# A change to a kernel

A Trainium2 kernel in Tile for eight cores. Each change is traced through the code before it is run; then its result is given, and at the end why.

## The inputs

From the reference program:

~~~python
kernel_name = 'mk_decoder_preln_d1_seqx_r8_05e152'
~~~

The reference program's inputs, by name, type and shape, before any split over the cores:

~~~text
x: bfloat16 [32, 128, 128]
ctx_1024: bfloat16 [32, 128, 128]
L0_attn_w_qkv: bfloat16 [384, 128]
L0_attn_w_out: bfloat16 [128, 128]
L0_xattn_Wq: bfloat16 [128, 128]
L0_xattn_bq: bfloat16 [128]
L0_xattn_Wk: bfloat16 [128, 128]
L0_xattn_bk: bfloat16 [128]
L0_xattn_Wv: bfloat16 [128, 128]
L0_xattn_bv: bfloat16 [128]
L0_xattn_Wo: bfloat16 [128, 128]
L0_xattn_bo: bfloat16 [128]
L0_ffn_gate_w: bfloat16 [128, 8]
L0_ffn_w1: bfloat16 [8, 128, 512]
L0_ffn_w2: bfloat16 [8, 512, 128]
~~~

## The kernel

This version passes the check below.

~~~python
import contextlib
import numpy as np
import ml_dtypes
import concourse.bass as bass
from concourse import mybir
F32 = mybir.dt.float32
BF = mybir.dt.bfloat16
I32 = mybir.dt.int32
U32 = mybir.dt.uint32
AF = mybir.ActivationFunctionType
ALU = mybir.AluOpType
AX = mybir.AxisListType
ET = mybir.EngineType
NEG = -1.0e30
SCALE = float(1.0 / np.sqrt(8.0))
EPS = 1e-5
REC_LO, REC_HI = 1.0e-25, 1.0e25
def input_shard_spec():
    s = (("core_a", "core_b", "hbm"), None, None)
    return {"x": s, "ctx_1024": s}
def _constants():
    i = np.arange(128)
    ident = np.eye(128, dtype=np.float32)
    j = np.arange(128)
    perm = np.zeros((128, 128), np.float32)
    perm[8 * (j // 8) + (j % 8 + 4) % 8, j] = 1.0
    qq = np.arange(32)[:, None]
    ko = np.arange(64)[None, :]
    d = qq + 32 - ko
    self_gen = np.where((d >= 0) & (d < 32), 0.0, NEG)
    self_first = np.where((d >= 0) & (d < 32) & (ko >= 32), 0.0, NEG)
    w = 15 - d
    cross_gen = np.where((w >= 0) & (w < 16), 0.0, NEG)
    cross_first = np.where((w >= 0) & (w < 16) & (w <= qq), 0.0, NEG)
    def rows(m, r0=0):
        z = np.zeros((128, m.shape[1]), np.float32)
        z[r0:r0 + m.shape[0]] = m
        return z
    mk = [np.tile(np.concatenate([first, gen, gen, gen], axis=1), (4, 1))
          for gen, first in ((self_gen, self_first), (cross_gen, cross_first))]
    e32r = np.tile(np.eye(32), (4, 1))
    vmask = ((i % 32) // 8)[:, None] == np.arange(4)[None, :]
    vm = np.repeat(vmask[:, :, None], 128, axis=2).astype(np.float32).reshape(128, 512)
    ow = np.zeros((128, 160), np.float32)
    ow[:, 32:] = 1.0
    cba = [ident, perm, mk[0], e32r, vm, mk[1], ow]
    inv = 1.0 / 10000.0 ** (np.arange(0, 8, 2, dtype=np.float64) / 8)
    ang = np.arange(128)[None, :] * inv[(i % 4)][:, None]
    sgn = np.where(i % 8 < 4, -1.0, 1.0)[:, None]
    t, j = np.arange(128)[:, None], np.arange(32)[None, :]
    m_self = np.where(j >= 31 - t, 0.0, NEG)
    m_cross = np.where(j[:, :16] <= t, 0.0, NEG)
    iota = np.tile(np.arange(8, dtype=np.float64), (128, 1))
    cf = np.concatenate([np.cos(ang), np.sin(ang) * sgn, iota, m_self, m_cross], axis=1).astype(np.float32)
    bf = ml_dtypes.bfloat16
    return np.concatenate(cba, axis=1).astype(bf), cf
def kernel(tc, ins, outs):
    nc = tc.nc
    cba_np, cf_np = _constants()
    cba_d = nc.inline_tensor(cba_np.view(np.uint8), name="cba").bitcast(BF)
    cf_d = nc.inline_tensor(cf_np, name="cf")
    V, S, T, G = nc.vector, nc.scalar, nc.tensor, nc.gpsimd
    with tc.sbuf_pool(name="sb", bufs=1) as sb, tc.sbuf_pool(name="wk", bufs=3) as wk, \
            tc.sbuf_pool(name="fb", bufs=1) as fb, tc.tile_pool(name="dr", bufs=1, space=bass.MemoryType.DRAM) as dr, \
            tc.psum_pool(name="pX", bufs=1) as pX, tc.psum_pool(name="pS", bufs=2) as pS, \
            tc.psum_pool(name="pM", bufs=3) as pM:
        x = sb.tile([128, 2, 2, 128], BF, name="x")
        wn = sb.tile([128, 8, 128], BF, name="wn")
        cba = sb.tile([128, cba_np.shape[1]], BF, name="cbat")
        cf = sb.tile([128, 312], F32, name="cft")
        ctx = sb.tile([128, 2, 2, 128], BF, name="ctx")
        def load_tokens(eng, t, p, src):
            eng.dma_start(out=t[:, p].rearrange("m q c -> m (q c)"),
                          in_=src[2 * p:2 * p + 2].flatten().rearrange("(m f) -> m f", f=256))
        load_tokens(nc.sync, x, 0, ins["x"])
        load_tokens(nc.sync, x, 1, ins["x"])
        nc.scalar.dma_start(out=wn[:, 0:3, :], in_=ins["L0_attn_w_qkv"].rearrange("(g p) c -> p g c", p=128))
        nc.sync.dma_start(out=cba[:, 0:544], in_=cba_d[:, 0:544])
        nc.sync.dma_start(out=cf[:], in_=cf_d[:, :])
        nc.scalar.dma_start(out=cba[:, 544:], in_=cba_d[:, 544:])
        for p in range(2):
            load_tokens(nc.sync, ctx, p, ins["ctx_1024"])
        for k, nm in enumerate(["L0_attn_w_out", "L0_xattn_Wq", "L0_xattn_Wk", "L0_xattn_Wv", "L0_xattn_Wo"]):
            nc.sync.dma_start(out=wn[:, 3 + k, :], in_=ins[nm][:, :])
        bqk = sb.tile([128, 2], BF, name="bqk")
        nc.sync.dma_start(out=bqk[:, 0:1], in_=ins["L0_xattn_bq"].rearrange("(c o) -> c o", o=1))
        nc.sync.dma_start(out=bqk[:, 1:2], in_=ins["L0_xattn_bk"].rearrange("(c o) -> c o", o=1))
        bvo = sb.tile([128, 4, 128], BF, name="bvo")
        V.memset(bvo[:], 0.0)
        nc.sync.dma_start(out=bvo[0:1, 0, :], in_=ins["L0_xattn_bv"].rearrange("(o c) -> o c", o=1))
        nc.sync.dma_start(out=bvo[0:1, 1, :], in_=ins["L0_xattn_bo"].rearrange("(o c) -> o c", o=1))
        nc.sync.dma_start(out=bvo[0:1, 2, :], in_=ins["L0_xattn_bq"].rearrange("(o c) -> o c", o=1))
        nc.sync.dma_start(out=bvo[0:1, 3, :], in_=ins["L0_xattn_bk"].rearrange("(o c) -> o c", o=1))
        gw = sb.tile([128, 8], BF, name="gw")
        nc.sync.dma_start(out=gw[:], in_=ins["L0_ffn_gate_w"][:, :])
        w1 = sb.tile([128, 8, 512], BF, name="w1")
        w2 = sb.tile([128, 8, 512], BF, name="w2")
        for e0 in range(0, 8, 2):
            nc.sync.dma_start(out=w1[:, e0:e0 + 2, :], in_=ins["L0_ffn_w1"][e0:e0 + 2].rearrange("e c f -> c e f"))
            nc.sync.dma_start(out=w2[:, e0:e0 + 2, :].rearrange("p e (k c) -> p e k c", k=4),
                              in_=ins["L0_ffn_w2"][e0:e0 + 2].rearrange("e (p k) c -> p e k c", k=4))
        def splitter(t):
            o = [0]
            def take(n):
                a = t[:, o[0]:o[0] + n]
                o[0] += n
                return a
            return take
        take = splitter(cba)
        ident, perm = take(128), take(128)
        mk_self = take(256)
        e32 = take(32)
        vm = take(512).rearrange("p (v t) -> p v t", v=4)
        mk_cross = take(256)
        ow = take(160)
        cosT, sinT, iota = cf[:, 0:128], cf[:, 128:256], cf[:, 256:264]
        masks = {32: cf[:, 264:296], 16: cf[:, 296:312]}
        base_e = sb.tile([128, 512], F32, name="base_e")
        mhalf = sb.tile([128, 2], F32, name="mhalf")
        G.memset(mhalf[:], -0.5)
        G.memset(base_e[:], float(np.e))
        bqkf = sb.tile([128, 2], F32, name="bqkf")
        wT = sb.tile([128, 10, 128], BF, name="wT")
        xnT = sb.tile([128, 4, 160], BF, name="xnT")
        xnTs = sb.tile([128, 4, 160], BF, name="xnTs")
        ctxT = sb.tile([128, 4, 160], BF, name="ctxT")
        QKs = sb.tile([128, 4, 2, 160], BF, name="QKs")
        Ks = QKs[:, :, 1, :]
        Kc = sb.tile([128, 4, 160], BF, name="Kc")
        zf = sb.tile([128, 512], BF, name="zf")
        V.memset(zf[:], 0.0)
        for t in (xnTs, QKs[:, :, 1, :], ctxT, Kc):
            V.memset(t[:, :, 0:32], 0.0)
        dep = mybir.DependencyInfo(mybir.DependencyClass.NoSync, mybir.DependencyReason.DATA)
        rstd = [None]
        def behind_rstd(i):
            tc.add_manual_dep(i.ins, rstd[0].ins.name, dep, reason='Pool order')
        Vflat = [sb.tile([128, 2304], BF, name=n) for n in ("Vws", "Vwc")]
        Vws, Vwc = (t[:].rearrange("p (c h a d) -> p c h a d", c=8, h=16, a=2) for t in Vflat)
        def window_consts(k, eng):
            t = (Vws, Vwc)[k]
            i = eng.memset(Vflat[k][:].bitcast(F32), 0.0)
            if eng is G:
                behind_rstd(i)
        window_consts(0, V)
        def window_ones(k):
            t = (Vws, Vwc)[k]
            for a in range(2):
                behind_rstd(G.memset(t[64 * a:64 * a + 64, :, :, a, 8:9], 1.0))
        xfT = sb.tile([128, 2, 256], BF, name="xfT")
        cw = sb.tile([128, 4, 8], F32, name="cw")
        gate_tiles = [(sb.tile([128, 2], F32, name="t%d" % p), sb.tile([128, 2, 2, 8], F32, name="eq%d" % p))
                      for p in range(2)]
        xo = sb.tile([128, 2, 256], BF, name="xo")
        acc = sb.tile([128, 2, 2, 128], F32, name="acc")
        every = sb.tile([128, 2, 8, 256], BF, name="every")
        recs = sb.tile([128, 4, 16, 2], F32, name="recs")
        bad = sb.tile([128, 4, 32], BF, name="bad")
        scr = dr.tile([8, 160, 256], BF, name="scr")
        xres = pX.tile([128, 2, 2, 128], F32, name="xres")
        def wt(shape, dtype, name, bufs=None):
            return wk.tile(shape, dtype, name=name) if bufs is None else wk.tile(shape, dtype, name=name, bufs=bufs)
        def st():
            return pS.tile([128, 2, 512], F32, name="S", tag="S")
        def mt():
            return pM.tile([128, 512], F32, name="m", tag="m")
        def mtb():
            return pM.tile([128, 1024], BF, name="mb", tag="m")
        last_exp = [None]
        def evac(eng, out, in_):
            if eng is S:
                S.copy(out=out, in_=in_)
            else:
                V.tensor_copy(out=out, in_=in_)
        def norm_T(src, eng, out):
            s6 = wt([128, 2, 6], F32, name="s6")
            mv = wt([128, 2, 2], F32, name="mv")
            rs = wt([128, 2], F32, name="rs")
            xn = wt([128, 2, 128], BF, name="xn")
            for q in range(2):
                V.bn_stats(out=s6[:, q, :], in_=src[:, q, :])
            for q in range(2):
                V.bn_aggr(out=mv[:, q, :], in_=s6[:, q, :])
            V.tensor_scalar(out=rs[:], in0=mv[:, :, 1], scalar1=EPS, scalar2=None, op0=ALU.add)
            rstd[0] = G.tensor_tensor(out=rs[:], in0=rs[:], in1=mhalf[:], op=ALU.pow)
            yield
            for q in range(2):
                V.tensor_scalar(out=xn[:, q, :], in0=src[:, q, :], scalar1=mv[:, q, 0:1], scalar2=rs[:, q:q + 1],
                                op0=ALU.subtract, op1=ALU.mult)
            px = mtb()
            for q in range(2):
                T.transpose(px[:, 128 * q:128 * q + 128], xn[:, q, :], ident)
            evac(eng, out, px[:, 0:256] if len(out.shape) == 2 else
                 px[:, 0:256].rearrange("c (q b t) -> c b t q", q=2, b=2))
        def by_time(t, p):
            return t[:, 2 * p:2 * p + 2, 32:160].rearrange("c b (t q) -> c b t q", q=2)
        def s_tile(mk, g):
            S2 = st()
            S2v = S2[:].rearrange("p j (b c x) -> p j c b x", b=2, c=2)
            for c in range(2):
                for j in range(2):
                    R = slice(64 * g + 32 * j, 64 * g + 32 * j + 32)
                    T.matmul(S2v[:, j, c].rearrange("p b (v q) -> p b v q", v=4), lhsT=mk[R, 128 * c:128 * c + 128],
                             rhs=e32[R].unsqueeze(1).unsqueeze(1).to_broadcast([32, 2, 4, 32]),
                             start=(c == 0), stop=False, skip_group_check=True)
            return S2
        def project(p, OT, wo, bias):
            OTv = OT[:].rearrange("d (m q) -> d q m", q=2)
            for q in range(2):
                if bias is not None:
                    T.matmul(xres[:, p, q, :], lhsT=ow[:, 32:160], rhs=bias, start=False, stop=False, skip_group_check=True)
                T.matmul(xres[:, p, q, :], lhsT=OTv[:, q, :], rhs=wo, start=False, stop=True, skip_group_check=True)
        def guard(kind):
            r = recs[:, kind].rearrange("p h a -> p (h a)")
            low = wt([128, 32], BF, name="low")
            V.tensor_scalar(out=low[:], in0=r, scalar1=REC_LO, scalar2=None, op0=ALU.is_lt)
            V.scalar_tensor_tensor(out=bad[:, kind, :], in0=r, scalar=REC_HI, in1=low[:], op0=ALU.is_gt, op1=ALU.max)
        def attention(p, Q, K, Vw, mk, kind, wo, bias, evac_eng):
            P = wt([128, 4, 2, 2, 4, 32], BF, name="P", bufs=2)
            Ss = [s_tile(mk, g) for g in range(2)]
            for bb in range(2):
                for g in range(2):
                    S2 = Ss[g]
                    S2v = S2[:].rearrange("p j (b c v q) -> p j b c v q", b=2, c=2, v=4)
                    for qb in range(4):
                        for j in range(2):
                            R = slice(64 * g + 32 * j, 64 * g + 32 * j + 32)
                            a, c = qb // 2, qb % 2
                            T.matmul(S2v[64 * a:64 * a + 64, j, bb, c], lhsT=K[R, 2 * p + bb, 32 * qb:32 * qb + 64],
                                     rhs=Q[R, bb, :, 32 * qb:32 * qb + 32], start=False, stop=True,
                                     skip_group_check=True)
                for g in range(2):
                    last_exp[0] = S.activation(
                        out=P[:, 2 * g:2 * g + 2, bb].rearrange("p j c v q -> p j (c v q)"),
                        in_=Ss[g][:, :, 256 * bb:256 * bb + 256], func=AF.Exp, scale=SCALE)
            yield
            On = wt([128, 2, 128], BF, name="On")
            Om = mt()
            O = Om[:, 0:288].rearrange("p (h a d) -> p h a d", a=2, d=9)
            for h in range(16):
                r, v = h // 4, h % 4
                for bb in range(2):
                    for c in range(2):
                        j = 2 * bb + c
                        T.matmul(O[32 * j:32 * j + 32, h], lhsT=P[:, r, bb, c, v, :], rhs=Vw[:, 4 * p + j, h],
                                 start=True, stop=True, skip_group_check=True)
            rec = recs[:, kind]
            V.reciprocal(out=rec, in_=O[:, :, :, 8])
            if kind == 3:
                guard(kind)
            V.tensor_tensor(out=On[:].rearrange("p a (h d) -> p h a d", d=8), in0=O[:, :, :, 0:8],
                            in1=rec.unsqueeze(3).to_broadcast([128, 16, 2, 8]), op=ALU.mult)
            if kind != 3:
                guard(kind)
            yield "on%d" % kind
            ps = mtb()
            for a in range(2):
                T.transpose(ps[:, 128 * a:128 * a + 128], On[:, a, :], ident)
            OT = wt([128, 256], BF, name="OT")
            evac(evac_eng, OT[:].rearrange("p (b a x) -> p a b x", b=2, a=2), ps[:, 0:256].rearrange("p (a b x) -> p a b x", a=2, b=2))
            project(p, OT, wo, bias)
            yield
        def vwin(p, src, w, bias, Vw):
            pv = mt()
            for bb in range(2):
                for c in range(2):
                    o = pv[:, (2 * bb + c) * 128:(2 * bb + c) * 128 + 128]
                    T.matmul(o, lhsT=src[:, 2 * p + bb, 32 * c:32 * c + 128], rhs=w,
                             start=True, stop=bias is None, skip_group_check=True)
                    if bias is not None:
                        T.matmul(o, lhsT=ow[:, 32 * c:32 * c + 128], rhs=bias, start=False, stop=True, skip_group_check=True)
            for a in range(2):
                S.copy(out=Vw[64 * a:64 * a + 64, 4 * p:4 * p + 4, :, a, 0:8],
                       in_=pv[64 * a:64 * a + 64].rearrange("p (c h d) -> p c h d", c=4, d=8))
        def init_xres():
            T.matmul(xres[:].rearrange("m p q c -> m (p q c)"), lhsT=ident, rhs=x[:].rearrange("m p q c -> m (p q c)"),
                     start=True, stop=False, skip_group_check=True)
        def mask_q(Q, bb, qr):
            V.tensor_tensor(out=Q[:, bb], in0=vm, in1=qr.unsqueeze(1).to_broadcast([128, 4, 128]), op=ALU.mult)
        def self_attn(p):
            yield from norm_T(x[:, p], S, by_time(xnTs, p))
            yield
            pq = st()
            B = slice(2 * p, 2 * p + 2)
            for j, k in enumerate((0, 1, 2, 3)):
                T.matmul(pq[:, j // 2, (j % 2) * 256:(j % 2) * 256 + 256], lhsT=wT[:, k, :], rhs=xnTs[:, B, 32:160],
                         start=True, stop=True)
            yield
            Q = wt([128, 2, 4, 128], BF, name="Q", bufs=2)
            for bb in range(2):
                t1 = wt([128, 2, 128], BF, name="t1")
                t2 = wt([128, 2, 128], BF, name="t2")
                for j, (t, cs) in enumerate(((t1, cosT), (t2, sinT))):
                    V.tensor_tensor(out=t[:], in0=pq[:, j, :].rearrange("p (k b t) -> p b k t", k=2, b=2)[:, bb],
                                    in1=cs.unsqueeze(1).to_broadcast([128, 2, 128]), op=ALU.mult)
                V.tensor_tensor(out=QKs[:, 2 * p + bb, :, 32:160], in0=t1[:], in1=t2[:], op=ALU.add)
                mask_q(Q, bb, QKs[:, 2 * p + bb, 0, 32:160])
            vwin(p, xnTs, wT[:, 4, :], None, Vws)
            yield
            yield from attention(p, Q, Ks, Vws, mk_self, p, wT[:, 5, :], None, S)
        def cross_attn(p, evac_eng):
            yield from norm_T(xres[:, p], evac_eng, by_time(xnT, p))
            yield
            pq = mt()
            B = slice(2 * p, 2 * p + 2)
            T.matmul(pq[:, 0:256], lhsT=wT[:, 6, :], rhs=xnT[:, B, 32:160], start=True, stop=True)
            yield
            qr = wt([128, 2, 128], BF, name="qr")
            S.activation(out=qr[:], in_=pq[:, 0:256].rearrange("p (b t) -> p b t", b=2), func=AF.Identity,
                         bias=bqkf[:, 0:1], scale=1.0)
            Q = wt([128, 2, 4, 128], BF, name="Q", bufs=2)
            for bb in range(2):
                mask_q(Q, bb, qr[:, bb, :])
            yield
            yield from attention(p, Q, Kc, Vwc, mk_cross, 2 + p, wT[:, 9, :], bvo[:, 1, :], evac_eng)
        def gate_top2(p):
            pg = mt()
            t, eq = gate_tiles[p]
            m8 = wt([128, 2, 8], F32, name="m8")
            ix = wt([128, 2, 8], U32, name="ix")
            df = wt([128, 2], F32, name="df")
            for q in range(2):
                T.matmul(pg[:, q * 8:q * 8 + 8], lhsT=xfT[:, p, q * 128:q * 128 + 128], rhs=gw[:], start=True, stop=True)
            for q in range(2):
                V.max(out=m8[:, q, :], in_=pg[:, q * 8:q * 8 + 8])
            V.tensor_tensor(out=df[:], in0=m8[:, :, 1], in1=m8[:, :, 0], op=ALU.subtract)
            for q in range(2):
                V.max_index(out=ix[:, q, :], in_max=m8[:, q, :], in_values=pg[:, q * 8:q * 8 + 8])
            V.tensor_tensor(out=eq[:], in0=iota.unsqueeze(1).unsqueeze(1).to_broadcast([128, 2, 2, 8]),
                            in1=ix[:, :, 0:2].unsqueeze(3).to_broadcast([128, 2, 2, 8]), op=ALU.is_equal)
            G.tensor_tensor(out=t[:], in0=base_e[:, 0:2], in1=df[:], op=ALU.pow)
        def gate_weights(p):
            t, eq = gate_tiles[p]
            s1 = wt([128, 2], F32, name="s1")
            c12 = wt([128, 2, 2], F32, name="c12")
            u = wt([128, 2, 2, 8], F32, name="u")
            V.tensor_scalar(out=s1[:], in0=t[:], scalar1=1.0, scalar2=None, op0=ALU.add)
            V.reciprocal(out=c12[:, :, 0], in_=s1[:])
            V.tensor_tensor(out=c12[:, :, 1], in0=t[:], in1=c12[:, :, 0], op=ALU.mult)
            V.tensor_tensor(out=u[:], in0=eq[:], in1=c12[:].unsqueeze(3).to_broadcast([128, 2, 2, 8]), op=ALU.mult)
            V.tensor_tensor(out=cw[:, 2 * p:2 * p + 2, :], in0=u[:, :, 0], in1=u[:, :, 1], op=ALU.add)
        def ffn_in(p, eng):
            yield from norm_T(xres[:, p], eng, xfT[:, p, :])
            yield "xf" if p == 0 else None
            gate_top2(p)
            yield
            V.tensor_copy(out=acc[:, p], in_=xres[:, p])
            gate_weights(p)
            yield
        def layer(p, last=S):
            yield from self_attn(p)
            yield from cross_attn(p, last)
            yield from ffn_in(p, last)
        def qkv_weights():
            pw = mtb()
            for k, (s, idm) in enumerate([(0, ident), (1, ident), (0, perm), (1, perm), (2, ident)]):
                T.transpose(pw[:, k * 128:k * 128 + 128], wn[:, s, :], idm)
            S.copy(out=wT[:, 0:5, :].rearrange("p k c -> p (k c)"), in_=pw[:, 0:640])
        def rest_of_weights():
            pw2 = mtb()
            for k in range(5):
                T.transpose(pw2[:, k * 128:k * 128 + 128], wn[:, 3 + k, :], ident)
            S.copy(out=wT[:, 5:10, :].rearrange("p k c -> p (k c)"), in_=pw2[:, 0:640])
        def context_kv(p):
            pc = mtb()
            for q in range(2):
                T.transpose(pc[:, q * 128:q * 128 + 128], ctx[:, p, q, :], ident)
            S.copy(out=by_time(ctxT, p), in_=pc[:, 0:256].rearrange("c (q b t) -> c b t q", q=2, b=2))
            yield
            B = slice(2 * p, 2 * p + 2)
            pk = mt()
            T.matmul(pk[:, 0:256], lhsT=wT[:, 7, :], rhs=ctxT[:, B, 32:160], start=True, stop=True)
            S.activation(out=Kc[:, B, 32:160], in_=pk[:, 0:256].rearrange("p (b t) -> p b t", b=2), func=AF.Identity,
                         bias=bqkf[:, 1:2], scale=1.0)
            vwin(p, ctxT, wT[:, 8, :], bvo[:, 0, :], Vwc)
            yield
        ready = set()
        def step(*gens):
            for g in gens:
                if g in ready:
                    continue
                if next(g, None) in ("xf", "on3"):
                    ready.add(g)
        def finish_gens(*gens):
            for g in gens:
                for _ in g:
                    pass
        steps = [(p, e) for p in range(2) for e in range(8)]
        Hs, hTs = {}, {}
        def up(i, H=None, ks=range(4)):
            p, e = steps[i]
            if H is None:
                H = st()
            Hs[i] = H
            Hv = H[:].rearrange("p j (k t) -> p (j k) t", k=2)
            w1v = w1[:, e, :].rearrange("p (f k) -> p k f", k=4)
            for k in ks:
                T.matmul(Hv[:, k, :], lhsT=w1v[:, k, :], rhs=xfT[:, p, :], start=True, stop=True)
        def act(i, hT=None):
            if hT is None:
                hT = wt([128, 4, 256], BF, name="hT", bufs=6)
            hTs[i] = hT
            return S.activation(out=hT[:], in_=Hs[i][:].rearrange("p j (k t) -> p (j k) t", k=2), func=AF.Gelu)
        def down(i):
            p, e = steps[i]
            hT = hTs[i]
            Y = mt()
            Yv = Y[:, 0:256].rearrange("p (b c) -> p b c", b=2)
            for q in range(2):
                for k in range(4):
                    T.matmul(Yv[:, q, :], lhsT=hT[:, k, q * 128:q * 128 + 128], rhs=w2[:, e, k * 128:k * 128 + 128],
                             start=(k == 0), stop=(k == 3))
            for q in range(2):
                src = acc[:, p, q, :]
                dst = xo[:, p, 128 * q:128 * q + 128] if e == 7 else acc[:, p, q, :]
                V.scalar_tensor_tensor(out=dst, in0=Yv[:, q, :], scalar=cw[:, 2 * p + q, e:e + 1], in1=src,
                                       op0=ALU.mult, op1=ALU.add)
        def send(p):
            ev = every[:, p]
            with tc.collective(replica_groups=[list(range(8))], shared_outs=[ev], sems=1) as cc:
                (recv,) = cc.sems
                cc.remote_dma_broadcast_einops(ev, xo[:, p, :], remote_sem=recv, repeat="R p f -> S p R f")
                cc.wait_inc(recv, 16, acquire=[ev])
            o = outs[0].rearrange("(r p b) (t q) c -> p (b t) r (q c)", p=2, b=2, q=2)
            nc.sync.dma_start(out=o[p], in_=ev)
        with contextlib.nullcontext():
            A, B = layer(0), layer(1, V)
            C0, C1 = context_kv(0), context_kv(1)
            f = mt()
            for _ in range(8):
                T.matmul(f[:], lhsT=zf[:, 0:128], rhs=zf[:], start=True, stop=True)
            step(A)
            qkv_weights()
            step(A)
            step(A)
            step(B)
            init_xres()
            window_ones(0)
            window_consts(1, G)
            window_ones(1)
            behind_rstd(G.tensor_copy(out=bqkf[:], in_=bqk[:]))
            step(A)
            step(B)
            rest_of_weights()
            step(C0, C1)
            step(A)
            step(B)
            step(C0)
            step(A)
            step(B)
            step(C1)
            while ready != {A, B}:
                step(A)
                step(B)
            NB = 2
            pf = mt()
            H = st()
            up(0, H, (0,))
            T.matmul(pf[0:1, 0:128], lhsT=ow[:, 32:33], rhs=bad[:].rearrange("p k x -> p (k x)"), start=True, stop=True)
            up(0, H, (1, 2, 3))
            flag = wt([1, 1], I32, name="flag", bufs=1)
            V.tensor_reduce(out=flag[:], in_=pf[0:1, 0:128], axis=AX.X, op=ALU.max)
            ready.clear()
            step(A)
            step(B)
            up(1)
            for i in range(NB):
                g = act(i)
                if i == 0:
                    tc.add_manual_dep(g.ins, last_exp[0].ins.name, dep, reason="keep the table sets apart")
        def exact_attention(k, W, qn, kv, out):
            nc.sync.dma_start(out=scr[k, 0:32, :], in_=zf[0:32, 0:256])
            nc.sync.dma_start(out=scr[k, 32:160, :], in_=kv[:])
            KV = fb.tile([128, 32, 256], BF, name="KV")
            pr = fb.tile([128, 32, 128], F32, name="pr")
            sx = fb.tile([128, 32, 16], F32, name="sx")
            mx = fb.tile([128, 16], F32, name="mx")
            o = fb.tile([128, 128], F32, name="o")
            src = scr[k, 33 - W:33 - W + 128, :]
            nc.sync.dma_start(out=KV[:, 0:W, :], in_=bass.AP(src.tensor, src.offset, [[256, 128], [256, W], [1, 256]]))
            p4 = pr[:, 0:W, :].rearrange("p w (h d) -> p w h d", d=8)
            sw = sx[:, 0:W, :]
            V.tensor_tensor(out=pr[:, 0:W, :], in0=KV[:, 0:W, 0:128], in1=qn.unsqueeze(1).to_broadcast([128, W, 128]), op=ALU.mult)
            V.tensor_reduce(out=sw, in_=p4, axis=AX.X, op=ALU.add)
            V.scalar_tensor_tensor(out=sw, in0=sw, scalar=SCALE, in1=masks[W].unsqueeze(2).to_broadcast([128, W, 16]),
                                   op0=ALU.mult, op1=ALU.add)
            V.tensor_reduce(out=mx[:], in_=sw.rearrange("p w h -> p h w"), axis=AX.X, op=ALU.max)
            V.tensor_tensor(out=sw, in0=sw, in1=mx[:].unsqueeze(1).to_broadcast([128, W, 16]), op=ALU.subtract)
            G.tensor_tensor(out=sw, in0=base_e[:, 0:W * 16].rearrange("p (w h) -> p w h", h=16), in1=sw, op=ALU.pow)
            V.tensor_reduce(out=mx[:], in_=sw.rearrange("p w h -> p h w"), axis=AX.X, op=ALU.add)
            V.reciprocal(out=mx[:], in_=mx[:])
            V.tensor_tensor(out=p4, in0=KV[:, 0:W, 128:256].rearrange("p w (h d) -> p w h d", d=8),
                            in1=sw.unsqueeze(3).to_broadcast([128, W, 16, 8]), op=ALU.mult)
            V.tensor_reduce(out=o[:], in_=pr[:, 0:W, :].rearrange("p w c -> p c w"), axis=AX.X, op=ALU.add)
            V.tensor_tensor(out=out.rearrange("p (h d) -> p h d", d=8), in0=o[:].rearrange("p (h d) -> p h d", d=8),
                            in1=mx[:].unsqueeze(2).to_broadcast([128, 16, 8]), op=ALU.mult)
        def exact_project(p, Ox, wo, bias):
            ps = mtb()
            for bb in range(2):
                T.transpose(ps[:, 128 * bb:128 * bb + 128], Ox[:, bb, :], ident)
            OT = wt([128, 256], BF, name="OT")
            V.tensor_copy(out=OT[:], in_=ps[:, 0:256])
            project(p, OT, wo, bias)
        def exact_pair(p):
            Ox = fb.tile([128, 2, 128], BF, name="Ox")
            for bb in range(2):
                b = 2 * p + bb
                qn = fb.tile([128, 128], F32, name="qn")
                kv = fb.tile([128, 256], BF, name="kv")
                tp, pv = mtb(), mt()
                for k in range(2):
                    T.transpose(tp[:, 128 * k:128 * k + 128], QKs[:, b, k, 32:160], ident)
                T.matmul(pv[:, 0:128], lhsT=xnTs[:, b, 32:160], rhs=wT[:, 4, :], start=True, stop=True)
                V.tensor_copy(out=qn[:], in_=tp[:, 0:128])
                V.tensor_copy(out=kv[:, 0:128], in_=tp[:, 128:256])
                V.tensor_copy(out=kv[:, 128:256], in_=pv[:, 0:128])
                exact_attention(b, 32, qn[:], kv, Ox[:, bb, :])
            exact_project(p, Ox, wT[:, 5, :], None)
            finish_gens(norm_T(xres[:, p], V, by_time(xnT, p)))
            for bb in range(2):
                b = 2 * p + bb
                qn = fb.tile([128, 128], F32, name="qn")
                kv = fb.tile([128, 256], BF, name="kv")
                pm = mt()
                for k, (src, w, bias) in enumerate(((xnT, 6, 2), (ctxT, 7, 3), (ctxT, 8, 0))):
                    o = pm[:, 128 * k:128 * k + 128]
                    T.matmul(o, lhsT=src[:, b, 32:160], rhs=wT[:, w, :], start=True, stop=False, skip_group_check=True)
                    T.matmul(o, lhsT=ow[:, 32:160], rhs=bvo[:, bias, :], start=False, stop=True, skip_group_check=True)
                V.tensor_copy(out=qn[:], in_=pm[:, 0:128])
                V.tensor_copy(out=kv[:], in_=pm[:, 128:384])
                exact_attention(4 + b, 16, qn[:], kv, Ox[:, bb, :])
            exact_project(p, Ox, wT[:, 9, :], bvo[:, 1, :])
        unsafe = nc.values_load(flag[0:1, 0:1], min_val=0, max_val=256)
        with tc.If(unsafe != 0):
            init_xres()
            for p in range(2):
                exact_pair(p)
            finish_gens(norm_T(xres[:, 0], V, xfT[:, 0, :]))
            gate_top2(0)
            for i in range(NB):
                up(i)
                act(i, hTs[i])
        with contextlib.nullcontext():
            step(A)
            step(B)
            up(NB)
            step(B)
            for i in range(NB, 16):
                act(i)
                down(i - 2)
                step(B)
                if i + 1 < 16:
                    up(i + 1)
                if i == 9:
                    send(0)
            down(14)
            down(15)
            send(1)
~~~

## The check

Each version is built for the chip and then run in the instruction-level simulator with its race detector on. The run must end, and the outputs must be finite and agree with the reference within bounds. A version can fail by a data race, a semaphore race, a deadlock, NaN or inf, wrong values, a read of memory that it has not written, or a refusal by the build. The simulator fills memory that was never written with NaN and refuses most reads of bytes that still belong to an earlier tile. Tile gives a tile its slot at its first write; tiles of one tag take their slots in the order in which the code first writes them, while other ready work may be reordered; a deadlock over slots is found when the kernel is built.

## Change 1, to the kernel above

~~~diff
--- before.py
+++ after.py
@@ -132,7 +132,11 @@
         for t in (xnTs, QKs[:, :, 1, :], ctxT, Kc):
             V.memset(t[:, :, 0:32], 0.0)
         dep = mybir.DependencyInfo(mybir.DependencyClass.NoSync, mybir.DependencyReason.DATA)
-        rstd = [None]
+        rstd, xf_T, S_last = [None], [None], {}
+        def warm(out, after):
+            n = out.shape[-1]
+            w = T.matmul(out, lhsT=zf[:, 0:128], rhs=zf[:, 0:n], start=True, stop=True, skip_group_check=True)
+            tc.add_manual_dep(w.ins, after.ins.name, dep, reason="PE order")
         def behind_rstd(i):
             tc.add_manual_dep(i.ins, rstd[0].ins.name, dep, reason='Pool order')
         Vflat = [sb.tile([128, 2304], BF, name=n) for n in ("Vws", "Vwc")]
@@ -189,7 +193,7 @@
                                 op0=ALU.subtract, op1=ALU.mult)
             px = mtb()
             for q in range(2):
-                T.transpose(px[:, 128 * q:128 * q + 128], xn[:, q, :], ident)
+                xf_T[0] = T.transpose(px[:, 128 * q:128 * q + 128], xn[:, q, :], ident)
             evac(eng, out, px[:, 0:256] if len(out.shape) == 2 else
                  px[:, 0:256].rearrange("c (q b t) -> c b t q", q=2, b=2))
         def by_time(t, p):
@@ -226,7 +230,7 @@
                         for j in range(2):
                             R = slice(64 * g + 32 * j, 64 * g + 32 * j + 32)
                             a, c = qb // 2, qb % 2
-                            T.matmul(S2v[64 * a:64 * a + 64, j, bb, c], lhsT=K[R, 2 * p + bb, 32 * qb:32 * qb + 64],
+                            S_last[g] = T.matmul(S2v[64 * a:64 * a + 64, j, bb, c], lhsT=K[R, 2 * p + bb, 32 * qb:32 * qb + 64],
                                      rhs=Q[R, bb, :, 32 * qb:32 * qb + 32], start=False, stop=True,
                                      skip_group_check=True)
                 for g in range(2):
@@ -234,8 +238,11 @@
                         out=P[:, 2 * g:2 * g + 2, bb].rearrange("p j c v q -> p j (c v q)"),
                         in_=Ss[g][:, :, 256 * bb:256 * bb + 256], func=AF.Exp, scale=SCALE)
             yield
+            Om = mt()
+            if kind == 3:
+                for k in (0, 0, 1):
+                    warm(Om[:, 288:512], S_last[k])
             On = wt([128, 2, 128], BF, name="On")
-            Om = mt()
             O = Om[:, 0:288].rearrange("p (h a d) -> p h a d", a=2, d=9)
             for h in range(16):
                 r, v = h // 4, h % 4
@@ -455,11 +462,13 @@
             NB = 2
             pf = mt()
             H = st()
+            warm(H[:, 0, :], xf_T[0])
             up(0, H, (0,))
             T.matmul(pf[0:1, 0:128], lhsT=ow[:, 32:33], rhs=bad[:].rearrange("p k x -> p (k x)"), start=True, stop=True)
             up(0, H, (1, 2, 3))
             flag = wt([1, 1], I32, name="flag", bufs=1)
             V.tensor_reduce(out=flag[:], in_=pf[0:1, 0:128], axis=AX.X, op=ALU.max)
+            unsafe = nc.values_load(flag[0:1, 0:1], min_val=0, max_val=256)
             ready.clear()
             step(A)
             step(B)
@@ -530,7 +539,6 @@
                 V.tensor_copy(out=kv[:], in_=pm[:, 128:384])
                 exact_attention(4 + b, 16, qn[:], kv, Ox[:, bb, :])
             exact_project(p, Ox, wT[:, 9, :], bvo[:, 1, :])
-        unsafe = nc.values_load(flag[0:1, 0:1], min_val=0, max_val=256)
         with tc.If(unsafe != 0):
             init_xres()
             for p in range(2):
@@ -541,13 +549,15 @@
                 up(i)
                 act(i, hTs[i])
         with contextlib.nullcontext():
-            step(A)
-            step(B)
+            down(0)
+            step(A)
             up(NB)
+            step(B)
             step(B)
             for i in range(NB, 16):
                 act(i)
-                down(i - 2)
+                if i > 2:
+                    down(i - 2)
                 step(B)
                 if i + 1 < 16:
                     up(i + 1)
~~~

### Trace

1. The diff, hunk by hunk.
 - Hunk 1: `rstd` gains siblings `xf_T` and `S_last`; helper `warm` adds a PE matmul of `zf` into a given PSUM range, with a NoSync edge to an earlier PE instruction.
 - Hunk 2: `norm_T` stores its last transpose in `xf_T[0]`.
 - Hunk 3: `attention` stores the last score matmul per `g` in `S_last[g]`.
 - Hunk 4: `Om = mt()` moves above `On`; for `kind == 3` three warm matmuls write `Om[:, 288:512]`.
 - Hunk 5: a warm matmul writes `H[:, 0, :]` ahead of `up(0, H, (0,))`; `values_load` of `flag` moves here.
 - Hunk 6: the old `values_load` goes.
 - Hunk 7: after the `If`, `down(0)` is put first, `step(B)` moves behind `up(NB)`, and the loop skips `down(i - 2)` for i = 2. Touched: a `pM` slot, `acc[:, 0]`, `cw[:, 0:2, 0]`, and the order of tag S.

2. `warm` operands. `zf` is [128, 512] BF and `V.memset(zf[:], 0.0)` fills it. For `Om[:, 288:512]`, n = 224, so rhs is `zf[:, 0:224]` and the stationary operand is 128 columns. The output is 128 partitions × 224 fp32, inside one 2 KiB bank. For `H[:, 0, :]`, n = 512, exactly one bank. All are legal for TensorE.

3. Does the warm matmul into `Om` spoil the PV results? Those use columns 0:288, each a single matmul with `start=True`, so none adds to an older value. The Trainium skill's PSUM page says `first_mm` clears has_written bits and not data; the finished columns therefore survive a clear. Nothing reads 288:512. `O` is 16·2·9 = 288 columns, so the ranges are disjoint.

4. Is `S_last[k]` set when `warm` runs? The bb/g loops fill keys 0 and 1 before the first `yield` of `attention`, and the warm calls come after it, in the same generator. B's score matmuls are therefore the most recent unless A's cross attention ran between; either way both keys hold PE instructions already traced. `mt()` of `Om` has no other `mt` between its old and new place, so tag m keeps its order.

5. `H[:, 0, :]` and `up(0, H, (0,))`. `Hv` index k = 0 is bank j = 0, columns 0:256; k = 1 is columns 256:512 of it. Each up matmul uses `start=True` and overwrites the warm zeros; columns 0:512 are all covered by k = 0, 1. Two writes on the one PE queue land in issue order. Does `xf_T[0]` exist? `norm_T` has run many times by then. This is clean.

6. `values_load` of `flag`: `V.tensor_reduce(out=flag[:], ...)` is written on the line above it. The register value is used at `tc.If(unsafe != 0)`. No code in between writes `flag`.

7. Now `down(0)`. What does it read? `steps[0]` is (0, 0), so p = 0, e = 0. It reads `hTs[0]`, `w2[:, 0]`, and then, per q, `scalar=cw[:, 2 * p + q, e:e + 1]`, that is `cw[:, 0, 0:1]` and `cw[:, 1, 0:1]`, with `src = acc[:, p, q, :]` as in1. With e = 0, `dst` is `acc[:, 0, q, :]` too. `hTs[0]` is there: `act(0)` ran before the `If`. Question: who has written `acc[:, 0]` and `cw[:, 0:2]` by then?

8. Writers of `acc` in the printed code: `V.tensor_copy(out=acc[:, p], in_=xres[:, p])` in `ffn_in`, and `down` itself. Writers of `cw`: the last line of `gate_weights(p)`, called by `ffn_in` right after that copy. There is no memset of either. So the place of generator A decides.

9. A's position by hand. `ffn_in(0)` yields at: (a) inside `norm_T` after the pow; (b) `yield "xf"` after `xfT` is written; (c) after `gate_top2(0)`; (d) after the `acc` copy and `gate_weights`. The loop `while ready != {A, B}` steps A until it returns "xf", adds it to `ready`, and skips it from there. So A rests at (b), however many trips B needs for "on3"; A's own attention gives "on0" and "on2", which do not match. After `ready.clear()`, one `step(A)` runs `gate_top2(0)` and rests at (c). No further `step(A)` stands before the `If`: the lines there are `step(B)`, `up(1)`, and two `act`.

10. Does the `If` body write them? `init_xres` writes `xres`; `exact_pair` writes `Ox`, `qn`, `kv`, `scr`, `xres`, `xnT`; then `xfT`, `gate_top2(0)` (into `t`, `eq`), `up`, `act`. None writes `acc` or `cw`; and the branch is conditional anyway.

11. So the new order after the `If` is `down(0)`, then `step(A)`, which moves A from (c) to (d). In the version before, `step(A)` came first, and `down(0)` came at i = 2. Now the first `scalar_tensor_tensor` of `down(0)` reads `cw[:, 0, 0:1]` and `acc[:, 0, 0, :]` with no write anywhere earlier in the program. Could the scheduler save it by moving the copy up? Tile derives its dependencies from the traced order: the copy into `acc[:, 0]` follows `down(0)`'s read and write of the same bytes, so it is held behind them. `cw`'s write is likewise held behind the read.

12. What follows the read: NaN·Y + NaN goes into `acc[:, 0]`, and then A's copy overwrites it with `xres`. Expert 0's part for p = 0 is lost as well, since i = 2 no longer calls `down(0)`. That would be a wrong value at the end, but it lies behind the unwritten read.

13. The rest of hunk 7. B: `step(B)` twice takes it through `norm_T` and `xfT[:, 1]`; the loop then gives `gate_top2(1)` at i = 2 and its weights at i = 3, well before `down(8)`. Loop trips: i = 3 gives `down(1)`, i = 9 gives `down(7)` and then `send(0)`, i = 15 gives `down(13)`, then 14 and 15. `up(2)` takes the S slot of H(0), which `act(0)` has read. No cycle of waits shows.

14. Weighing. The warm matmuls and the moved `values_load` close. The unwritten read of `cw` and `acc` in `down(0)` is certain on every schedule and is met before any lost contribution shows in an output. A wrong sum is only a consequence of the same order. The forecast is a failure by a read of memory never written.

Verdict before the run: it reads memory that it has not written, or goes out of bounds (chance of passing: 3 in 100).

### Result

The version read memory that it had not written, or went out of bounds.

~~~text
concourse.bass_interp.WorkerFailure: Worker process crashed during simulation: 1 (exit code 1), 2 (exit code 1), 3 (exit code 1), 4 (exit code 1), 5 (exit code 1), 6 (exit code 1), 7 (exit code 1), 8 (exit code 1)
Worker 1 raised RuntimeError: Attempt to read data for sbuf tensor acc_180 (id: 35) accessed memory that's uninitialized
(The other workers' errors are in this exception's `raised`, and on stderr.)
~~~

## Trying a fix

Steps 7 to 11 already found this fault. The message's uninitialized `acc_180` is the tile `acc`, read by `down(0)` ahead of the `step(A)` that first writes it and `cw`. A repair must restore copy and weights before `down(0)`; swapping these two lines keeps `down(0)` early.

~~~diff
--- before.py
+++ after.py
@@ -550,6 +550,6 @@
                 act(i, hTs[i])
         with contextlib.nullcontext():
+            step(A)
             down(0)
-            step(A)
             up(NB)
             step(B)
~~~

`step(A)` now copies `xres[:, 0]` into `acc[:, 0]` and writes `cw[:, 0:2]` before `down(0)` adds expert 0 once; `i > 2` avoids a second addition. That step takes no tag m tile, so the order of PSUM slots is unchanged. The remaining risk is a second fault behind the crash, in `up(NB)` ahead of both `step(B)` calls. No slot cycle appears there, and B still writes its weights at i = 3, before `down(8)`. Chance of passing: 94 in 100.

The patched version passed the check.

The run confirms the order `step(A)`, then `down(0)`: the patched version passes the simulator's check (it was not run on a chip). The patch cures the fault by placing both first writes before their reads. It gives up only `down(0)` standing ahead of `step(A)`; `down(0)` is still ahead of `up(NB)` and of the loop. The warm matmuls and the moved `values_load` passed only together with it, so no run tested either alone.

## Why change 1 failed

The rule comes from code and message: a tile is read only after a write placed before it in the code, and Tile's dependencies follow the traced order, so a later copy cannot move ahead of the read. Before the change, `step(A)` stood first and `down(0)` came at i = 2.

The failing version's result on a chip would be wrong too (not run): `down(0)` would compute from leftover bytes, and the copy would then overwrite them.

The trace in hindsight. The forecast was right. Step 9 decided it by placing A at (c), before the `acc` copy; steps 8, 10 and 11 closed every other writer. One detail is false: step 1 lists the order of tag S as touched by hunk 7, but neither `down(0)` nor the moved `step(A)` and `step(B)` calls `st()`. It is tag m whose order changes, because the `mt()` of `down(0)` now comes ahead of B's `px`. The verdict does not rest on it. The message confirms the unwritten read of `acc`; it does not mention `cw`, whose lack of a writer rests on the code. The lost expert 0 share in step 12 is a consequence of the same order (not run), and the patched version does not have it, because `step(A)` comes first there. The patched version keeps the warm matmuls and the moved `values_load`, and it passed, which settles those doubts of steps 3 to 6 for the simulator only.

To carry over. When an accumulating call is moved across a `step` of a generator, count the yields to find where the generator rests, and check that the initial write of the accumulator and its weights is traced before the moved call.
